# A change to a kernel

A Trainium2 kernel in raw Bass for eight cores. Each change is traced through the code before it is run; then its result is given, and at the end why.

## The inputs

From the reference program:

~~~python
kernel_name = 'mk_flamingo_gated_d4_seqx_r8_5a6b1c'
~~~

The reference program's inputs, by name, type and shape, before any split over the cores:

~~~text
x: float32 [8, 56, 256]
ctx_2048: float32 [8, 1500, 256]
mask_BxS2_ik0: int32 [8, 1500]
mask_BxS2_bf1: bool [8, 1500]
g_xattn: float32 [4]
g_ffn: float32 [4]
L0_xattn_Wq: float32 [256, 256]
L0_xattn_bq: float32 [256]
L0_xattn_Wk: float32 [256, 256]
L0_xattn_bk: float32 [256]
L0_xattn_Wv: float32 [256, 256]
L0_xattn_bv: float32 [256]
L0_xattn_Wo: float32 [256, 256]
L0_xattn_bo: float32 [256]
L0_xattn_ln_gamma: float32 [256]
L0_xattn_ln_beta: float32 [256]
L0_xattn_residual_scale: float32 []
L0_ffn_w_gate_router: float32 [8, 256]
L0_ffn_w_gate_proj: float32 [8, 96, 256]
L0_ffn_w_up_proj: float32 [8, 96, 256]
L0_ffn_w_down_proj: float32 [8, 256, 96]
L1_xattn_Wq: float32 [256, 256]
L1_xattn_Wk: float32 [256, 64]
L1_xattn_Wv: float32 [256, 64]
L1_xattn_Wo: float32 [256, 256]
L1_ffn_gate_w: float32 [32, 256]
L1_ffn_Wg: float32 [32, 96, 256]
L1_ffn_Wu: float32 [32, 96, 256]
L1_ffn_Wd: float32 [32, 256, 96]
L2_xattn_Wq: float32 [256, 256]
L2_xattn_Wg: float32 [256, 256]
L2_xattn_bg: float32 [256]
L2_xattn_Wkv: float32 [512, 256]
L2_xattn_Wo: float32 [256, 256]
L2_ffn_W_router: float32 [256, 8]
L2_ffn_We_gate: float32 [8, 256, 176]
L2_ffn_We_up: float32 [8, 256, 176]
L2_ffn_We_down: float32 [8, 176, 256]
L2_ffn_Ws_gate: float32 [256, 352]
L2_ffn_Ws_up: float32 [256, 352]
L2_ffn_Ws_down: float32 [352, 256]
L3_xattn_Wq: float32 [256, 256]
L3_xattn_bq: float32 [256]
L3_xattn_Wkv: float32 [256, 512]
L3_xattn_bkv: float32 [512]
L3_xattn_Wp: float32 [256, 256]
L3_xattn_bp: float32 [256]
L3_ffn_wa: float32 [256, 16]
L3_ffn_rg: float32 [16, 256, 128]
L3_ffn_rgb: float32 [16, 128]
L3_ffn_rw1: float32 [16, 256, 128]
L3_ffn_rb1: float32 [16, 128]
L3_ffn_rw2: float32 [16, 128, 256]
L3_ffn_rb2: float32 [16, 256]
L3_ffn_sg: float32 [2, 256, 128]
L3_ffn_sgb: float32 [2, 128]
L3_ffn_sw1: float32 [2, 256, 128]
L3_ffn_sb1: float32 [2, 128]
L3_ffn_sw2: float32 [2, 128, 256]
L3_ffn_sb2: float32 [2, 256]
~~~

## The kernel

This version passes the check below. Parts that the changes do not touch are left out, as marked.

~~~python
import math
import numpy as np
import concourse.bass as bass
from concourse import mybir
from contextlib import ExitStack
FP32 = mybir.dt.float32
BF16 = mybir.dt.bfloat16
U32 = mybir.dt.uint32
# ... lines 9 to 14 stand in the diff
X_AXIS = mybir.AxisListType.X
XY_AXES = mybir.AxisListType.XY
N_CORES = 8
B, S, D = 8, 56, 256
TP = 64
P2 = 2 * TP
T = 1500
KP, KN = 125, 12
KC = 500
H, HD = 16, 16
# ... lines 25 to 28 left out
def wait(engine, semaphore, value):
    if value > 0:
        engine.wait_ge(semaphore, value)
# ... lines 32 to 36 left out
    def sb(self, name, shape, dt=FP32):
        return (self.region or self.kept).enter_context(self.nc.sbuf_tensor(name, shape, dt))
    def sem(self, name):
        return self.kept.enter_context(self.nc.semaphore(name))
# ... lines 41 to 54 left out
    def sb(self, name, shape, dt=FP32):
        return self.stack.enter_context(self.P.nc.sbuf_tensor(f"{self.name}_{name}", shape, dt))
    def free(self):
        self.stack.close()
class Setup:
    def __init__(self, P):
        self.P = P
        P.x, P.xn = P.sb("x", [P2, D]), P.sb("xn", [P2, D])
        P.xnT = P.sb("xnT", [128, KT, P2])
        P.norm_stats, P.norm_mean_var = P.sb("norm_stats", [P2, 6]), P.sb("norm_mean_var", [P2, 2])
        P.norm_var_eps, P.norm_sd, P.norm_rstd = P.sb("norm_var_eps", [P2, 1]), P.sb("norm_sd", [P2, 1]), P.sb("norm_rstd", [P2, 1])
# ... lines 66 to 78 left out
    def sync(self, sp):
        P = self.P
        sp.dma_start(P.ctxT[:], P.dram["own_ctxT"].rearrange("(c p) t -> p c t", p=128)).then_inc(P.ctx_loaded, 16)
        sp.dma_start(P.x[:], P.dram["x"]).then_inc(P.x_loaded, 16)
        sp.dma_start(P.ident[:], P.dram["ident"]).then_inc(P.consts_loaded, 16)
        sp.dma_start(self.raw[:], P.dram["raw_gates"]).then_inc(P.consts_loaded, 16)
        sp.dma_start(P.consts[:], P.dram["consts"]).then_inc(P.consts_loaded, 16)
        sp.dma_start(P.pair_sum[:], P.dram["pair_sum"]).then_inc(P.consts_loaded, 16)
# ... lines 87 to 99 left out
class Norm:
    def __init__(self, P, stage, bridge=(0, 0, None)):
        self.P, self.n, self.bridge = P, stage + 1, bridge
        self.turned = [P.ps[:, 7 - c, 0:P2] for c in range(KT)]
# ... lines 104 to 123 left out
    def copy(self, act):
        P, nc, n = self.P, self.P.nc, self.n
        act.wait_ge(P.norm_turned, n)
        nc.scalar.activation(P.xnT[:, 1, :], self.turned[1], ACT.Copy).then_inc(P.xnT_ready, 1)
    def tensor(self, pe):
        self.turn(pe)
        self.P.keep_busy(self.bridge[1], self.bridge[2])
        pe.wait_ge(self.P.xnT_ready, 2 * self.n)
    def turn(self, pe):
        P, nc, n = self.P, self.P.nc, self.n
        pe.wait_ge(P.consts_loaded, 4 * 16)
        P.keep_busy(self.bridge[0], self.bridge[2])
        pe.wait_ge(P.norm_xn, n)
        for c in range(KT):
            last = nc.tensor.transpose(self.turned[c], P.xn[:, c * 128:(c + 1) * 128], P.ident[:])
        last.then_inc(P.norm_turned, 1)
class Weights:
    SHARED, EARLY_RING, LATE_RING = 4, 9, 7
    W_IN, W_DOWN = 2 * KT * 256, 2 * D
    def __init__(self, P, early_pairs):
        self.P, self.early_pairs = P, early_pairs
        P.weights = self
# ... lines 146 to 150 left out
        sb = self.P.sb
# ... lines 152 to 154 left out
    def allocate_late(self, keys, x3):
        shaped = lambda w_in, w_down: (w_in.rearrange("p (t c n) -> p t c n", t=2, c=KT), w_down.rearrange("p (t d) -> p t d", t=2))
        self.keys, self.x3 = keys, x3
        self.late.append(shaped(keys.wkv[:].rearrange("p c n -> p (c n)"), keys.bkv[:]))
        for r in range(2):
            at, end = r * (self.W_IN + self.W_DOWN), (r + 1) * (self.W_IN + self.W_DOWN)
            self.late.append(shaped(x3.early_free[:, at:at + self.W_IN], x3.early_free[:, at + self.W_IN:end]))
    def buffers(self, g):
        r, _ = self.place(g)
        return (self.early if g < self.early_pairs else self.late)[r]
    def place(self, g):
        if g < self.early_pairs:
# ... lines 167 to 175 stand in the diff
            if g >= self.early_pairs:
                through = max(self.early_pairs, g - self.LATE_RING + 1)
                if r == self.SHARED:
                    sp.wait_ge(self.keys.row_ready, 1)
                elif r == self.SHARED + 1:
                    sp.wait_ge(self.x3.score_done, self.x3.EARLY_FREE)
            wait(sp, P.up_done, through)
            wait(sp, P.down_done, through)
            w_in, w_down = self.buffers(g)
            sp.dma_start(w_in[:, :, :, 0:2 * F], P.dram[f"f{ffn.k}_w_in"][i]).then_inc(P.w_loaded[r], 16)
            sp.dma_start(w_down[0:F], P.dram[f"f{ffn.k}_w_down"][i]).then_inc(P.w_loaded[r], 16)
class Ffn:
    UP_BANKS, LEAD = (0, 1, 7, 5), 2
    UP_RING = len(UP_BANKS)
    def __init__(self, P, k, first, E, n, F, routing, per, biased=False):
# ... lines 191 to 194 left out
        sb = lambda name, shape, dt=FP32: P.sb(f"f{k}_{name}", shape, dt)
# ... lines 196 to 200 left out
        if k == 0:
            P.ffn_loaded = P.sem("ffn_loaded")
            P.router_done, P.logits_ready, P.exp_ready = P.sem("router_done"), P.sem("logits_ready"), P.sem("exp_ready")
            P.act_done, P.h_done, P.turn_done, P.hT_done = P.sem("act_done"), P.sem("h_done"), P.sem("turn_done"), P.sem("hT_done")
            P.acc_ready, P.comb_done = P.sem("acc_ready"), P.sem("comb_done")
            P.wT_wanted, P.wT_done, P.wT_ready = P.sem("wT_wanted"), P.sem("wT_done"), P.sem("wT_ready")
        if k == 0:
            P.act_g, P.h, P.hT, P.acc = P.sb("act_g", [P2, 2, 128]), P.sb("h", [P2, 2, 128]), P.sb("hT", [128, 2, P2]), P.sb("acc", [P2, D])
            P.route = P.sb("route", [P2, 4, 32])
            P.top, P.top_at, P.top_at_f = P.sb("top", [P2, 8]), P.sb("top_at", [P2, 8], U32), P.sb("top_at_f", [P2, 8])
            P.share, P.row_sums = P.sb("share", [P2, 2]), P.sb("row_sums", [P2, 3])
            P.w_blk, P.w_pair, P.w_blkT = P.sb("w_blk", [P2, 32]), P.sb("w_pair", [P2, 16]), P.sb("w_blkT", [32, P2])
# ... lines 213 to 218 left out
        self.turn_ps = [P.ps[0:F, 2 + b, 0:P2] for b in range(2)]
        self.acc_ps, self.comb_ps = P.ps[:, 4, 0:D], P.ps[:, 5, 0:D]
        self.logits_ps, self.wT_ps = P.ps[:, 6, 0:E], P.ps[0:n, 6, 128:128 + P2]
# ... lines 222 to 227 left out
    def tensor(self, pe):
# ... lines 229 to 236 left out
        def up(i):
            g = self.first + i
            r, lap = P.weights.place(g)
            w_in, _ = P.weights.buffers(g)
            pe.wait_ge(P.w_loaded[r], 32 * lap)
            wait(pe, P.h_done, g - self.UP_RING + 1)
# ... lines 243 to 252 left out
        def turn(i):
            g = self.first + i
            pe.wait_ge(P.h_done, g + 1)
            wait(pe, P.hT_done, g - 1)
            nc.tensor.transpose(self.turn_ps[i % 2], self.h[:, i % 2, :], P.ident[:]).then_inc(P.turn_done, 1)
        def down(i):
            g = self.first + i
            pe.wait_ge(P.hT_done, g + 1)
            _, w_down = P.weights.buffers(g)
# ... lines 262 to 280 left out
    def scalar(self, act):
# ... lines 282 to 285 left out
        if self.routing == "softmax_of_top":
            nc.scalar.activation(self.share[:, 1:2], self.share[:, 0:1], ACT.Exp).then_inc(P.exp_ready, 1)
        elif self.routing == "sigmoid":
            nc.scalar.activation(self.probs[:], self.logits[:], ACT.Sigmoid).then_inc(P.exp_ready, 1)
        else:
            nc.scalar.activation(self.probs[:], self.logits[:], ACT.Exp).then_inc(P.exp_ready, 1)
        P.load_table(gate_function)
        def gate(i):
            g = self.first + i
            act.wait_ge(P.up_done, g + 1)
            wait(act, P.h_done, g - 1)
            nc.scalar.activation(self.act_g[:, i % 2, :], self.up_ps[i % self.UP_RING][:, 0:F], gate_function).then_inc(P.act_done, 1)
        def take(i):
            g = self.first + i
            act.wait_ge(P.turn_done, g + 1)
            wait(act, P.down_done, g - 1)
            nc.scalar.activation(self.hT[:, i % 2, :], self.turn_ps[i % 2], ACT.Copy).then_inc(P.hT_done, 1)
# ... lines 303 to 307 left out
    def vector(self, dve):
# ... lines 309 to 311 left out
        for i in range(self.n // 2):
            g = self.first + i
            dve.wait_ge(P.act_done, g + 1)
            wait(dve, P.turn_done, g - 1)
# ... lines 316 to 329 left out
    def route(self, dve):
# ... lines 331 to 379 left out
        by_copy = self.w_blk[:].rearrange("p (i t) -> p i t", t=2)
# ... lines 381 to 400 left out
class Xattn0:
    HH, HQ, VW, NB, RING = 8, 4, 32, 4, 3
    def __init__(self, P):
        self.P = P
        self.norm = Norm(P, 0)
        sb, sem = lambda name, *a: P.sb("x0_" + name, *a), lambda name: P.sem("x0_" + name)
# ... lines 407 to 415 left out
        self.score_done, self.clip_done, self.exp_done, self.pv_done = sem("score_done"), sem("clip_done"), sem("exp_done"), sem("pv_done")
        self.num_done, self.den_done, self.taken, self.o_done = sem("num_done"), sem("den_done"), sem("taken"), sem("o_done")
        self.var_ready, self.std_ready = sem("var_ready"), sem("std_ready")
        self.score_ps = [P.ps[:, 3 + 2 * p:5 + 2 * p, :] for p in range(2)]
        self.out_ps = P.ps[:, 7, :]
# ... lines 421 to 446 left out
        last = u - self.RING
# ... lines 448 to 451 left out
    def tensor(self, pe, next_layer):
# ... lines 453 to 473 left out
        def scores(n):
            wait(pe, self.clip_done, n - 1)
# ... lines 476 to 480 left out
            last.then_inc(self.score_done, 1)
        def weigh(n):
            pe.wait_ge(self.exp_done, n + 1)
            for head in range(H):
                g, k = head % self.NB, head // self.NB
                h, r, a = head // self.HH, head // self.HQ % 2, head % self.HQ
                last = nc.tensor.matmul(self.out_ps[self.VW * g:self.VW * (g + 1), k * S:(k + 1) * S], self.v[:, n, head, :],
                                        self.probs[n % 2][:, r, h * self.HQ + a, :], start=(n == 0), stop=(n == KN - 1),
                                        skip_group_check=True)
            last.then_inc(self.pv_done, 1)
# ... lines 491 to 528 left out
    def scalar(self, act, next_layer):
# ... lines 530 to 539 left out
        for h in range(2):
            act.wait_ge(self.q_done, h + 1)
            nc.scalar.activation(self.qT[:, h, :], self.score_ps[h][:, 0, 0:S], ACT.Identity, bias=self.bq[:, h:h + 1]).then_inc(self.q_ready, 1)
        act.wait_ge(self.scale_ready, 1)
        for n in range(KN):
            act.wait_ge(self.clip_done, n + 1)
            wait(act, self.pv_done, n - 1)
            nc.scalar.activation(self.probs[n % 2][:], self.clipped[n % 2][:], ACT.Exp, bias=self.ebias[:, n:n + 1],
                                 scale=self.escale[:, n:n + 1]).then_inc(self.exp_done, 1)
# ... lines 549 to 554 left out
    def vector(self, dve, next_layer):
# ... lines 556 to 570 left out
        for n in range(KN):
            dve.wait_ge(self.score_done, n + 1)
            wait(dve, self.exp_done, n - 1)
            nc.vector.tensor_scalar(self.clipped[n % 2][:].rearrange("p h a q -> p h (a q)"), self.score_ps[n % 2][0:KP, :, 0:self.HH * S], -200.0, 200.0,
                                    ALU.max, ALU.min).then_inc(self.clip_done, 1)
        dve.wait_ge(self.pv_done, KN)
        nc.vector.tensor_copy(self.num[:], self.out_ps[:, 0:self.NB * S]).then_inc(self.num_done, 1)
# ... lines 578 to 584 left out
        nc.vector.tensor_tensor(self.oT[:, :, 0:S], self.num[:].rearrange("p (k q) -> p k q", q=S),
                                self.unit[:].rearrange("p (k q) -> p k q", q=S), ALU.mult).then_inc(self.taken, 1)
# ... lines 587 to 599 left out
class Xattn1:
    G, HG, GD, VW, MASKED, HIDDEN = 4, 4, 64, 32, -2.0 ** 100, -80.0
    PAIRS = 8
# ... lines 603 to 605 left out
    def __init__(self, P):
        self.P = P
        self.norm = Norm(P, 2)
        sb, sem = lambda name, *a: P.sb("x1_" + name, *a), lambda name: P.sem("x1_" + name)
# ... lines 610 to 620 left out
        self.score_done, self.exp_done, self.pv_done = sem("score_done"), sem("exp_done"), sem("pv_done")
        self.num_done, self.den_done, self.out_taken, self.o_done = sem("num_done"), sem("den_done"), sem("out_taken"), sem("o_done")
        self.shift_ps, self.out_ps, self.den_ps = P.ps[:, 6, 0:2 * P2], P.ps[:, 7, 0:self.WQ], P.ps[:, 7, 256:256 + self.WQ]
# ... lines 624 to 642 left out
    def project(self, pe, c3):
# ... lines 644 to 647 left out
        keys = slice(c3 * KC, (c3 + 1) * KC)
        for c in range(KT):
            nc.tensor.matmul(P.ps[:, 1 + c3, 0:KC], self.wk[:, c, :], P.ctxT[:, c, keys], start=(c == 0), stop=False)
        nc.tensor.matmul(P.ps[:, 1 + c3, 0:KC], self.k_pick[:], self.k_rows[:, keys], start=False, stop=True).then_inc(self.proj_done, 1)
    def take_projection(self, act, c3):
        P, nc = self.P, self.P.nc
        act.wait_ge(self.proj_done, c3 + 1)
        nc.scalar.activation(self.kx[:, c3 * KC:(c3 + 1) * KC], P.ps[:, 1 + c3, 0:KC], ACT.Copy).then_inc(self.proj_taken, 1)
# ... lines 656 to 677 left out
    def tensor(self, pe):
# ... lines 679 to 686 left out
        for u in range(2 * self.THIRDS * self.G):
            g, c3, t = u % self.G, u // self.G % self.THIRDS, u // self.G // self.THIRDS
            rows = slice(g * 32, (g + 1) * 32)
            if u % 2 == 0:
                wait(pe, self.max_done, u // 2 - 3)
            nc.tensor.matmul(self.bank(u), self.qx[rows, t * P2:(t + 1) * P2], self.kx[rows, c3 * KC:(c3 + 1) * KC], start=True, stop=True).then_inc(self.first_done, 1)
# ... lines 693 to 698 left out
        def scores(u):
            n, half = divmod(u, 2)
            wait(pe, self.exp_done, u - 2)
# ... lines 702 to 706 left out
            last.then_inc(self.score_done, 1)
        def weigh(n):
            pe.wait_ge(self.exp_done, 2 * n + 2)
            for g in range(self.G):
                last = nc.tensor.matmul(self.out_ps[self.VW * g:self.VW * (g + 1), :], self.v[:, n, g, :], self.probs[n % 2][:, g, :],
                                        start=(n == 0), stop=(n == KN - 1), skip_group_check=True)
            last.then_inc(self.pv_done, 1)
# ... lines 714 to 729 left out
    def scalar(self, act):
# ... lines 731 to 733 left out
        for u in range(2 * KN):
            n, half = divmod(u, 2)
            act.wait_ge(self.score_done, u + 1)
            wait(act, self.pv_done, n - 1)
            nc.scalar.activation(self.probs[n % 2][:, 2 * half:2 * half + 2, :], P.ps[0:KP, 2 * (u % 3):2 * (u % 3) + 2, 0:self.WQ], ACT.Exp,
                                 bias=self.ebias[:, n:n + 1], scale=self.escale[:, n:n + 1]).then_inc(self.exp_done, 1)
    def vector(self, dve):
# ... lines 741 to 756 left out
        dve.wait_ge(self.pv_done, KN)
        nc.vector.tensor_copy(self.num[:], self.out_ps).then_inc(self.num_done, 1)
# ... lines 759 to 764 left out
class Xattn2:
    RING = 3
    N_LOADS = 6
    def __init__(self, P):
        self.P = P
        self.norm = Norm(P, 4)
        sb, sem = lambda name, *a: P.sb("x2_" + name, *a), lambda name: P.sem("x2_" + name)
# ... lines 772 to 775 left out
        self.kv_done, self.low_done, self.relu_done, self.exp_done = (sem(n) for n in ("kv_done", "low_done", "relu_done", "exp_done"))
# ... lines 777 to 781 left out
        self.out_ps = P.ps[:, 5, 0:4 * TP].rearrange("p (h w t) -> p h w t", h=2, w=2)
# ... lines 783 to 797 left out
    def tensor(self, pe):
# ... lines 799 to 801 left out
        def project(n):
            wait(pe, self.v_done, n - 1)
            wait(pe, self.low_done, n - 1)
# ... lines 805 to 817 left out
        for bank, weights, done in ((self.q_ps, self.wq, self.q_done), (self.gate_ps, self.wg, self.gate_done)):
# ... lines 819 to 839 left out
    def scalar(self, act):
# ... lines 841 to 844 left out
        nc.scalar.activation(self.eq[:], self.lq[:], ACT.Exp).then_inc(self.q_exp, 1)
        for n in range(KN):
            r = n % self.RING
            act.wait_ge(self.kv_done, n + 1)
            wait(act, self.fk_done, n - 2)
            nc.scalar.activation(self.pos[r][:], self.k_ps[n % 2], ACT.Relu).then_inc(self.relu_done, 1)
            act.wait_ge(self.low_done, n + 1)
            nc.scalar.activation(self.ek[r][:], self.low[r][:], ACT.Exp).then_inc(self.exp_done, 1)
# ... lines 853 to 857 left out
    def vector(self, dve):
# ... lines 859 to 867 left out
        def features(n):
            r = n % self.RING
            dve.wait_ge(self.relu_done, n + 1)
            dve.wait_ge(self.exp_done, n + 1)
            wait(dve, self.sum_done, n - 2)
            nc.vector.tensor_tensor(self.fk[r][:], self.pos[r][:], self.ek[r][:], ALU.add).then_inc(self.fk_done, 1)
        for n in range(KN):
            r = n % self.RING
            dve.wait_ge(self.kv_done, n + 1)
            wait(dve, self.sum_done, n - 2)
            nc.vector.tensor_copy(self.vx[r][:, :, 0:128], self.v_ps[n % 2].rearrange("p (h d) -> p h d", h=2)).then_inc(self.v_done, 1)
            wait(dve, self.exp_done, n - 2)
# ... lines 880 to 898 left out
class Queries3:
    PAIRS = H // 2
# ... lines 901 to 905 left out
        sb, sem = lambda name, *a: P.sb("q3_" + name, *a), lambda name: P.sem("q3_" + name)
# ... lines 907 to 912 left out
        sb = lambda name, *a: P.sb("q3_" + name, *a)
# ... lines 914 to 929 left out
    def turn(self, pe):
        P, nc = self.P, self.P.nc
        pe.wait_ge(self.parts_done, 1)
        pe.wait_ge(P.ident16_ready, 1)
        turned = self.turn_ps.rearrange("p (n t) -> p n t", t=TP)
        for p in range(self.PAIRS):
            for t in range(2):
                last = nc.tensor.transpose(turned[:, 2 * p + t, :], self.q_parts[:, p].rearrange("p x d -> p (x d)"), P.ident16[0:TP, 0:TP])
        last.then_inc(self.turned, 1)
# ... lines 939 to 956 left out
    def spread(self, dve):
        P, nc = self.P, self.P.nc
        dve.wait_ge(self.turned, 1)
        nc.vector.tensor_tensor(self.qS[:], self.turn_ps.rearrange("p (n t) -> p n t", t=P2),
                                self.pair_mask[:].unsqueeze(1).broadcast_to([self.ROWS, self.PAIRS, P2]), ALU.mult).then_inc(self.qS_ready, 1)
class Keys3:
    TILES = 6
    SLABS = B * KN // TILES
    ROWS = TILES * KP
    PAIRS = B * KN // 2
# ... lines 967 to 969 left out
    def __init__(self, P, queries):
        self.P, self.queries = P, queries
        sb, sem = lambda name, *a: P.sb("k3_" + name, *a), lambda name: P.sem("k3_" + name)
        self.wkv, self.bkv = sb("wkv", [128, KT, 2 * D]), sb("bkv", [128, 2 * D])
        self.v_scale = sb("v_scale", [128, 2])
        self.row = sb("row", [KP, D])
# ... lines 976 to 980 left out
        self.turn_done, self.part0_done, self.rest_done = sem("turn_done"), sem("part0_done"), sem("rest_done")
# ... lines 982 to 997 left out
        self.steps = [w[:].bitcast(BF16) for w in self.whole]
# ... lines 999 to 1009 left out
    def sync(self, sp, first_keys):
        def load(s):
            r = s % self.CTX_RING
            wait(sp, self.kv_done, self.TILES * (s - self.CTX_RING + 1))
            sp.dma_start(self.ctx[r][:], self.P.dram["all_ctxT"][s].rearrange("p (c t) -> p c t", c=KT)).then_inc(self.ctx_in[r], 16)
        def store(s):
            for x, done in enumerate((self.part0_done, self.part1_done, self.part2_done)):
                sp.wait_ge(done, 2 * s + 2)
                sp.dma_start(self.kT_dram[x, :, s * self.ROWS:(s + 1) * self.ROWS].rearrange("(h p) t -> p h t", p=128),
                             self.part[x][:].rearrange("p h a n -> p h (a n)")).then_inc(self.stored[x], 16)
        sp.wait_ge(self.P.x_done, 6)
        for s in range(self.CTX_RING):
            load(s)
        for s in range(self.SLABS):
            if s >= 1 and s + self.CTX_RING - 1 < self.SLABS:
                load(s + self.CTX_RING - 1)
            if s >= self.LAG:
                store(s - self.LAG)
        for s in range(self.SLABS - self.LAG, self.SLABS - 1):
            store(s)
        first_keys(sp)
        store(self.SLABS - 1)
    def tensor(self, pe):
# ... lines 1033 to 1049 left out
        def turn(s, h):
            if h == 0:
                pe.wait_ge(self.khat_done, s + 1)
            wait(pe, self.part0_done, 2 * s + h)
            wait(pe, self.rest_done, 2 * s + h)
            for j in range(self.TILES):
                last = nc.tensor.transpose(self.turn_ps[:, j // 3, (j % 3) * KP:(j % 3 + 1) * KP],
                                           self.k[s % self.K_RING][:, j, h * 128:(h + 1) * 128], P.ident[0:KP, 0:KP])
            last.then_inc(self.turn_done, 1)
# ... lines 1059 to 1088 left out
    def scalar(self, act):
        P, nc = self.P, self.P.nc
        def seed(q):
            wait(act, self.kv_taken, q - self.PAIR_RING + 1)
            nc.scalar.activation(self.kv_ps[q % self.PAIR_RING], self.bkv[0:KP].unsqueeze(1).broadcast_to([KP, 2, 2 * D]), ACT.Copy).then_inc(self.seeded, 1)
        def take(q):
            s, i = divmod(q, self.TILES // 2)
            act.wait_ge(self.kv_done, 2 * q + 2)
            if i == 0:
                wait(act, self.turn_done, 2 * (s - self.K_RING + 1))
            nc.scalar.activation(self.k[s % self.K_RING][:, 2 * i:2 * i + 2, :], self.kv_ps[q % self.PAIR_RING][:, :, 0:D], ACT.Copy)
            nc.scalar.activation(self.v32[:, 2 * q:2 * q + 2, :], self.kv_ps[q % self.PAIR_RING][:, :, D:2 * D], ACT.Copy).then_inc(self.kv_taken, 1)
        def first_part(s, h):
            act.wait_ge(self.turn_done, 2 * s + h + 1)
            wait(act, self.stored[0], 16 * s)
            nc.scalar.activation(self.part[0][:, h], self.turn_ps, ACT.Copy).then_inc(self.part0_done, 1)
        def second_part(s, h):
            act.wait_ge(self.rest_done, 2 * s + h + 1)
            wait(act, self.stored[1], 16 * s)
            nc.scalar.activation(self.part[1][:, h], self.rest[h][:], ACT.Copy).then_inc(self.part1_done, 1)
# ... lines 1109 to 1112 left out
        self.queries.norm.root(act, ACT.Exp)
        act.wait_ge(self.marked, 2)
        seed(2)
        for q in range(self.PAIRS):
            s, i = divmod(q, self.TILES // 2)
# ... lines 1118 to 1122 left out
            if q + self.PAIR_RING < self.PAIRS:
# ... lines 1124 to 1133 left out
    def wide(self, t):
        return t[:].unsqueeze(2).broadcast_to([KP, self.TILES * H, HD])
    def gpsimd(self, pool):
        P, nc = self.P, self.P.nc
        def last_part(s):
            for h in range(2):
                pool.wait_ge(self.part1_done, 2 * s + h + 1)
                wait(pool, self.stored[2], 16 * s)
                nc.gpsimd.tensor_tensor(self.part[2][:, h], self.rest[h][:], self.part[1][:, h], ALU.subtract).then_inc(self.part2_done, 1)
        for s in range(self.SLABS):
            pool.wait_ge(self.steps_done, s + 1)
            nc.gpsimd.tensor_tensor(self.heads(self.k[s % self.K_RING][:]), self.wide(self.scale[s % 2]), self.heads(self.steps[s % 2]), ALU.mult)\
# ... lines 1146 to 1150 left out
    def vector(self, dve):
        P, nc, link = self.P, self.P.nc, self.P.link
        def largest(s):
            link(nc.vector.tensor_reduce(self.row[:], self.v32[:, s * self.TILES:(s + 1) * self.TILES, :].rearrange("p n d -> p d n"), X_AXIS, ALU.max,
                                         apply_absolute_value=True))
            link(nc.vector.tensor_tensor(self.vmax[:], self.vmax[:], self.row[:], ALU.max))
        def scales(s):
            r = s % 2
            dve.wait_ge(self.kv_taken, self.TILES // 2 * (s + 1))
            wait(dve, self.khat_done, s - 1)
# ... lines 1161 to 1163 left out
        def steps(s):
            link(nc.vector.tensor_tensor(self.heads(self.whole[s % 2][:]), self.heads(self.k[s % self.K_RING][:]), self.wide(self.inv[s % 2]), ALU.mult))
            nc.vector.tensor_copy(self.steps[s % 2], self.whole[s % 2][:]).then_inc(self.steps_done, 1)
        def rest(s, h):
            dve.wait_ge(self.part0_done, 2 * s + h + 1)
            wait(dve, self.part2_done, 2 * (s - 1) + h + 1)
# ... lines 1170 to 1173 left out
        for s in range(self.SLABS):
# ... lines 1175 to 1177 left out
            steps(s)
# ... lines 1179 to 1183 left out
        nc.vector.tensor_copy(self.row[:, 0:1], self.vmax[:, 0:1]).then_inc(self.vmax_turned, 1)
# ... lines 1185 to 1188 left out
        link(nc.vector.tensor_reduce(self.v_scale[:], self.vscale_ps[:, 0:2 * KP].rearrange("p (h t) -> p h t", h=2), X_AXIS, ALU.max))
        link(nc.vector.tensor_scalar(self.v_scale[:], self.v_scale[:], 1.0 / 127.0, 1e-8, ALU.mult, ALU.max))
        link(nc.vector.reciprocal(self.vinv[:], self.v_scale[:]))
# ... lines 1192 to 1195 left out
        nc.vector.tensor_copy(self.row[:], self.vscale_ps[0:KP, 256:256 + D]).then_inc(self.row_ready, 1)
class Xattn3:
    PAIRS = H // 2
    CHUNK = 1000
    NC = B * T // CHUNK
    TILES, SPARE = CHUNK // KP, 128 - KP
# ... lines 1202 to 1207 stand in the diff
    EARLY_FREE = PAIRS * NC - NC + SLOT
    ROWS = 3 * 2 * HD
    def __init__(self, P, queries, keys):
        self.P, self.queries, self.keys = P, queries, keys
        sb, sem = lambda name, *a: P.sb("x3_" + name, *a), lambda name: P.sem("x3_" + name)
        self.wp, self.bp = sb("wp", [128, KT, D]), sb("bp", [128, D])
        self.loaded = sem("loaded")
        self.v_scaled, self.v8_done, self.v8_by_pool = sem("v_scaled"), sem("v8_done"), sem("v8_by_pool")
        self.k_loaded = [sem(f"k_loaded{r}") for r in range(self.K_SLOTS)]
# ... lines 1217 to 1222 stand in the diff
        self.score_ps = [P.ps[:, 2 + 2 * r:4 + 2 * r, 0:KC] for r in range(2)]
        self.turn_ps = P.ps[:, 6, :].bitcast(BF16).rearrange("p (n t) -> p n t", t=P2)
        self.turned_steps = P.ps[0:KP, 6, :].bitcast(U16).rearrange("p (n a t) -> p n a t", a=2, t=TP)
        self.sums_ps = P.ps[:, 7, 0:self.HALF * 2 * S].rearrange("p (b t) -> p b t", b=self.HALF)
        self.out_ps = P.ps[:, 0, 0:2 * 2 * S].rearrange("p (h t) -> p h t", h=2)
    def allocate_maxima(self):
        sb = lambda name, *a: self.P.sb("x3_" + name, *a)
        self.largest, self.bias, self.m = sb("largest", [P2, 2, 2 * self.NC]), sb("bias", [P2, 2]), sb("m", [P2, 1])
    def allocate(self):
        P, keys = self.P, self.keys
        s = Scratch(P, "x3")
        width = self.SLOT * self.CHUNK
        keys_ring = s.sb("kS", [128, self.K_SLOTS * width], BF16)
        self.kS = [keys_ring[0:self.ROWS, r * width:(r + 1) * width] for r in range(self.K_SLOTS)]
        last_first = (self.PAIRS - 1) * self.NC // self.SLOT % self.K_SLOTS
        free = self.K_SLOTS - self.NC // self.SLOT
        self.early_free = keys_ring[:, (last_first - free) * width:(last_first + 1) * width].bitcast(FP32)
# ... lines 1240 to 1247 stand in the diff
        self.o_half, self.oT = s.sb("o_half", [128, 2, TP]), s.sb("oT", [128, 2, TP])
        self.delta = P.acc
        s.free()
    def early_loads(self, sp):
        dram = self.P.dram
        sp.dma_start(self.wp[:], dram["x3_wp"].rearrange("(c p) n -> p c n", p=128)).then_inc(self.loaded, 16)
        sp.dma_start(self.bp[:], dram["x3_bp"]).then_inc(self.loaded, 16)
# ... lines 1255 to 1267 stand in the diff
        for x in range(3):
            sp.dma_start(self.kS[r][x * 2 * HD:(x + 1) * 2 * HD, :],
                         self.keys.kT_dram[x, p * 2 * HD:(p + 1) * 2 * HD, c * self.CHUNK:(c + self.SLOT) * self.CHUNK]).then_inc(self.k_loaded[r], 16)
    def sync_first(self, sp):
        sp.wait_ge(self.keys.kv_done, B * KN)
        sp.wait_ge(self.keys.steps_done, self.keys.SLABS)
        needed = -(-self.FIRST_SLOTS * self.SLOT * self.CHUNK // self.keys.ROWS)
        for x in range(3):
            sp.wait_ge(self.keys.stored[x], 16 * needed)
        for u in range(self.FIRST_SLOTS):
            self.load(sp, u)
    def tensor(self, pe):
# ... lines 1280 to 1282 left out
        pe.wait_ge(self.keys.row_ready, 1)
        def scores(bank, g, k):
            slot, at = self.kS[g // self.SLOT % self.K_SLOTS], g % self.SLOT * self.CHUNK + k * KC
            return nc.tensor.matmul(bank, self.queries.qS[:, g // self.NC, :], slot[:, at:at + KC], start=True, stop=True)
        def first(g, k):
            u = g // self.SLOT
            if g % self.SLOT == 0 and k == 0:
                pe.wait_ge(self.k_loaded[u % self.K_SLOTS], 48 * (u // self.K_SLOTS + 1))
            wait(pe, self.max_done, 2 * g + k - (3 if g <= self.NC else 1))
            scores(self.first_bank(g, k), g, k).then_inc(self.first_done, 1)
        def second(g):
            wait(pe, self.exp_done, g - 1)
            if g == 0:
                pe.wait_ge(self.max_done, 2 * self.NC)
            for k in range(2):
                last = scores(self.score_ps[g % 2][:, k, :], g, k)
# ... lines 1299 to 1319 stand in the diff
            pe.wait_ge(self.sums_taken, h + 1)
            pe.wait_ge(self.pick_ready, 1)
            for b in range(self.HALF):
                last = nc.tensor.matmul(self.out_ps[b * 2 * HD:(b + 1) * 2 * HD, h], self.pick[:], self.sums_by_group[:, h, b], start=(h == 0), stop=True,
                                        skip_group_check=True)
            last.then_inc(self.added, 1)
        chunks = self.PAIRS * self.NC
        for g in range(self.AHEAD):
            for k in range(2):
                first(g, k)
# ... lines 1330 to 1343 stand in the diff
            if g == chunks - self.NC // 2:
                pe.wait_ge(self.max_done, 2 * chunks)
                add_groups(0)
        weigh(chunks - 1)
        P.keep_busy(self.BRIDGE, 1)
        add_groups(1)
        P.keep_busy(self.BRIDGE, 1)
        pe.wait_ge(self.out_taken, 1)
        turned = P.ps[:, 3, 0:2 * 128].rearrange("p (h d) -> p h d", h=2)
        for h in range(2):
# ... lines 1354 to 1367 left out
    def scalar(self, act):
        P, nc = self.P, self.P.nc
        def exponential(g):
            p, c = divmod(g, self.NC)
# ... lines 1372 to 1389 stand in the diff
        wait(engine, self.v8_by_pool, g + 1 - by_vector)
    def gpsimd(self, pool):
        P, nc = self.P, self.P.nc
        pool.wait_ge(self.keys.row_ready, 1)
        for g in range(self.PAIRS * self.NC):
            p, c = divmod(g, self.NC)
            if g >= 2:
                self.wait_rounded(pool, g - 2)
            nc.gpsimd.tensor_tensor(self.v_steps[g % 2][:], self.keys.v32[:, c * self.TILES:(c + 1) * self.TILES, p * 2 * HD:(p + 1) * 2 * HD],
                                    self.keys.row[:, p * 2 * HD:(p + 1) * 2 * HD].unsqueeze(1).broadcast_to([KP, self.TILES, 2 * HD]), ALU.mult)\
                .then_inc(self.v_scaled, 1)
            if g % self.BY_VECTOR != 0:
                pool.wait_ge(self.v_scaled, g + 1)
                nc.gpsimd.tensor_scalar(self.v8[:, c * self.TILES:(c + 1) * self.TILES, p, :], self.v_steps[g % 2][:], ROUND, -ROUND, ALU.add, ALU.add)\
                    .then_inc(self.v8_by_pool, 1)
    def vector(self, dve):
        P, nc, link = self.P, self.P.nc, self.P.link
        def first(g):
            p, c = divmod(g, self.NC)
# ... lines 1409 to 1411 left out
            if c == self.NC - 1:
                dve.wait_ge(self.max_done, 2 * g + 2)
                link(nc.vector.tensor_reduce(self.m[:], self.largest[:, p % 2, :], X_AXIS, ALU.max, negate=True))
                link(nc.vector.tensor_tensor(self.m[:], self.m[:], self.queries.pair_scale[:, p:p + 1], ALU.mult))
# ... lines 1416 to 1424 stand in the diff
        def rounded_values(g):
            p, c = divmod(g, self.NC)
            if g % self.BY_VECTOR != 0:
                return
            dve.wait_ge(self.v_scaled, g + 1)
            nc.vector.tensor_scalar(self.v8[:, c * self.TILES:(c + 1) * self.TILES, p, :], self.v_steps[g % 2][:], ROUND, -ROUND, ALU.add, ALU.add)\
                .then_inc(self.v8_done, 1)
        chunks = self.PAIRS * self.NC
        dve.wait_ge(self.keys.row_ready, 1)
        for g in range(self.AHEAD):
            first(g)
            if self.AHEAD - 2 - self.V_AHEAD <= g < self.AHEAD - 2:
                rounded_values(g - self.AHEAD + 2 + self.V_AHEAD)
        dve.wait_ge(self.keys.part2_done, 2 * self.keys.SLABS)
# ... lines 1439 to 1446 stand in the diff
            if g + self.V_AHEAD < chunks:
# ... lines 1448 to 1453 stand in the diff
            link(nc.vector.tensor_scalar(self.rden[:, :, t], self.den[:], P.half_mask[:, t:t + 1], None, ALU.mult))
        by_copy = self.out[:].rearrange("p h (a t) -> p h a t", a=2)
        nc.vector.memset(by_copy[:, :, :, S:], 0.0)
# ... lines 1457 to 1463 stand in the diff
                                self.rden[:].rearrange("p n t -> p (n t)").unsqueeze(2).broadcast_to([P2, H, HD]), ALU.mult).then_inc(self.o_ready, 1)
        dve.wait_ge(self.o_turned, 1)
        back = P.ps[:, 1, 0:2 * 128].rearrange("p (h t) -> p h t", h=2)
        link(nc.vector.tensor_copy(self.o_half[:], back[:, :, 0:TP]))
# ... lines 1468 to 1471 left out
def build_program(nc, dram, out):
    P = Program(nc, dram, out)
    with P.kept:
# ... lines 1475 to 1479 left out
        f3 = Ffn(P, 3, 30, 16, 18, 128, "sigmoid", 1, biased=True)
        weights = Weights(P, f3.first)
        queries = Queries3(P)
        keys = Keys3(P, queries)
        x3 = Xattn3(P, queries, keys)
        with ExitStack() as P.region:
            P.ctxT = P.sb("ctxT", [128, KT, T])
            x0, x1, x2 = Xattn0(P), Xattn1(P), Xattn2(P)
            weights.allocate_early()
# ... lines 1489 to 1492 left out
        with ExitStack() as P.region:
            keys.allocate_values()
            queries.allocate()
            x3.allocate_maxima()
            keys.allocate()
            x3.allocate()
            weights.allocate_late(keys, x3)
        P.region = None
        stored = P.sem("stored")
        with nc.Block() as block:
            @block.sync
            def _(sp):
                setup.sync(sp)
                x0.early_loads(sp)
                f0.early_loads(sp)
                keys.early_loads(sp)
                for stage in (x1, f1, x2, f2, queries, x3, f3):
                    stage.early_loads(sp)
# ... lines 1511 to 1518 stand in the diff
            @block.tensor
            def _(pe):
                x0.tensor(pe, x1)
# ... lines 1522 to 1526 left out
                keys.tensor(pe)
                x3.tensor(pe)
                f3.tensor(pe)
            @block.scalar
            def _(act):
# ... lines 1532 to 1538 left out
                keys.scalar(act)
                x3.scalar(act)
                f3.scalar(act)
            @block.vector
            def _(dve):
# ... lines 1544 to 1550 left out
                f3.split_bias(dve)
                keys.vector(dve)
                x3.vector(dve)
                f3.vector(dve)
            @block.gpsimd
            def _(pool):
# ... lines 1557 to 1559 left out
                keys.gpsimd(pool)
                x3.gpsimd(pool)
def laid_out(i, core):
# ... lines 1563 to 1572 left out
    tile[0:S] = i["x"][core]
# ... lines 1574 to 1598 left out
    def pairs(a):
# ... lines 1600 to 1603 left out
    d["f0_w_down"] = pairs(tr(i["L0_ffn_w_down_proj"]))
    d["f1_router"] = i["L1_ffn_gate_w"].T
    d["f1_w_in"] = gate_up(tr(i["L1_ffn_Wg"]), tr(i["L1_ffn_Wu"]))
    d["f1_w_down"] = pairs(tr(i["L1_ffn_Wd"]))
# ... lines 1608 to 1615 left out
    d["f2_w_down"] = pairs(np.concatenate([i["L2_ffn_We_down"].reshape(-1, F, D), i["L2_ffn_Ws_down"].reshape(-1, F, D)]))
# ... lines 1617 to 1662 left out
~~~

## The check

Each version is built for the chip and then run in the instruction-level simulator with its race detector on. The run must end, and the outputs must be finite and agree with the reference within bounds. A version can fail by a data race, a semaphore race, a deadlock, NaN or inf, wrong values, a read of memory that it has not written, or a refusal by the build. The simulator fills memory that was never written with NaN and refuses most reads of bytes that still belong to an earlier tile.

## Change 1, to the kernel above

~~~diff
--- before.py
+++ after.py
@@ -9,6 +9,7 @@
 I32 = mybir.dt.int32
 U8 = mybir.dt.uint8
 U16 = mybir.dt.uint16
+FP16 = mybir.dt.float16
 I16 = mybir.dt.int16
 ALU = mybir.AluOpType
 ACT = mybir.ActivationFunctionType
@@ -167,9 +168,9 @@
             return g % self.EARLY_RING, g // self.EARLY_RING + 1
         r, lap = (g - self.early_pairs) % self.LATE_RING, (g - self.early_pairs) // self.LATE_RING + 1
         return r, lap + len(range(r, self.early_pairs, self.EARLY_RING))
-    def sync(self, sp, ffn):
+    def sync(self, sp, ffn, pairs=None):
         P = self.P
-        for i in range(ffn.n // 2):
+        for i in pairs or range(ffn.n // 2):
             g, F = ffn.first + i, ffn.F
             r, _ = self.place(g)
             through = g - self.EARLY_RING + 1
@@ -1202,6 +1203,7 @@
     AHEAD = NC + 2
     BRIDGE = 5
     GROUPS, HALF = 4, PAIRS // 2
+    DMA_EVERY, DMA_AT, STEP = 3, 1, 2.0 ** -24
     V_AHEAD, BY_SCALAR, BY_VECTOR = 3, 3, 4
     K_SLOTS, SLOT = 9, 2
     FIRST_SLOTS = 4
@@ -1217,6 +1219,7 @@
         self.first_done, self.max_done, self.bias_ready = sem("first_done"), sem("max_done"), sem("bias_ready")
         self.score_done, self.exp_done, self.spare_clear = sem("score_done"), sem("exp_done"), sem("spare_clear")
         self.pick_ready, self.sums_taken, self.added = sem("pick_ready"), sem("sums_taken"), sem("added")
+        self.turned_by_dma = sem("turned_by_dma")
         self.turn_done, self.copied, self.pv_done = sem("turn_done"), sem("copied"), sem("pv_done")
         self.out_taken, self.out_turned, self.o_ready, self.o_turned, self.oT_ready, self.o_done = (
             sem(n) for n in ("out_taken", "out_turned", "o_ready", "o_turned", "oT_ready", "o_done"))
@@ -1240,8 +1243,10 @@
         self.v8 = keys.values[0:KP].bitcast(BF16).rearrange("p (n h x d) -> p n h x d", h=self.PAIRS, x=2, d=2 * HD)[:, :, :, 0, :]
         self.v_steps = [s.sb(f"v_steps{r}", [KP, self.TILES, 2 * HD]) for r in range(2)]
         self.steps = [s.sb(f"steps{r}", [P2, self.CHUNK + self.SPARE], U16) for r in range(2)]
-        self.r8T = [s.sb(f"r8T{r}", [KP, self.TILES, 2, S], BF16) for r in range(2)]
-        self.out, self.o = s.sb("out", [P2, 2, 128]), s.sb("o", [P2, 2, 128])
+        self.tiled, self.tiledT = s.sb("tiled", [P2, self.TILES, 128], U16), s.sb("tiledT", [128, self.TILES, P2], U16)
+        self.r8T = [s.sb(f"r8T{r}", [KP, self.TILES, 2, S], U16) for r in range(2)]
+        self.out = s.sb("out", [P2, 2, 128])
+        self.o = self.out
         self.sums_by_group, self.pick = s.sb("sums_by_group", [P2, 2, self.HALF, 2 * S]), s.sb("pick", [P2, 2 * HD])
         self.sums, self.den = s.sb("sums", [P2, self.PAIRS, self.NC]), s.sb("den", [P2, self.PAIRS])
         self.rden = s.sb("rden", [P2, self.PAIRS, 2])
@@ -1255,13 +1260,31 @@
     N_LOADS = 2
     def first_bank(self, g, k):
         return self.P.ps[:, 2 * (g % 2 if g < self.NC else 0) + k, 0:KC]
-    def sync(self, sp):
+    def sync(self, sp, next_weights):
         for x in range(3):
             sp.wait_ge(self.keys.stored[x], 16 * self.keys.SLABS)
         sp.wait_ge(self.keys.row_ready, 1)
-        for u in range(self.FIRST_SLOTS, self.PAIRS * self.NC // self.SLOT):
-            wait(sp, self.score_done, self.SLOT * (u - self.K_SLOTS + 1))
+        slots, chunks = self.PAIRS * self.NC // self.SLOT, self.PAIRS * self.NC
+        for u in range(self.FIRST_SLOTS, self.K_SLOTS):
             self.load(sp, u)
+        sp.wait_ge(self.spare_clear, 3)
+        for g in range(chunks):
+            if self.by_dma(g):
+                sp.wait_ge(self.exp_done, g + 1)
+                wait(sp, self.pv_done, g - self.DMA_EVERY + 1)
+                sp.dma_start(self.tiledT[:], self.tiled[:].rearrange("p n t -> p (n t)"), transpose=True).then_inc(self.turned_by_dma, 16)
+            u = self.K_SLOTS + g // self.SLOT
+            if g % self.SLOT == self.SLOT - 1 and u < slots:
+                sp.wait_ge(self.score_done, g + 1)
+                self.load(sp, u)
+            if g == self.EARLY_FREE:
+                next_weights(sp)
+    def by_dma(self, g):
+        return g % self.DMA_EVERY == self.DMA_AT
+    def by_matmul(self, g):
+        return g - (g + 2) // 3
+    def chunk_of(self, j):
+        return j + (j + 1) // 2
     def load(self, sp, u):
         r = u % self.K_SLOTS
         p, c = divmod(u * self.SLOT, self.NC)
@@ -1299,21 +1322,26 @@
             last.then_inc(self.score_done, 1)
         def turn(g):
             pe.wait_ge(self.exp_done, g + 1)
-            pe.wait_ge(self.spare_clear, 2)
-            wait(pe, self.copied, g)
-            bits = self.steps[g % 2][:].bitcast(BF16)
+            pe.wait_ge(self.spare_clear, 3)
+            wait(pe, self.copied, self.by_matmul(g))
+            bits = self.steps[self.by_matmul(g) % 2][:].bitcast(BF16)
             for i in range(self.TILES):
                 last = nc.tensor.transpose(self.turn_ps[:, i, :], bits[:, i * KP:i * KP + 128], P.ident16[:])
             last.then_inc(self.turn_done, 1)
         def weigh(g):
             p, c = divmod(g, self.NC)
             self.wait_rounded(pe, g)
-            pe.wait_ge(self.copied, g + 1)
+            if self.by_dma(g):
+                pe.wait_ge(self.turned_by_dma, 16 * (g // self.DMA_EVERY + 1))
+                counts = self.tiledT[0:KP].bitcast(FP16).rearrange("p n (a t) -> p n a t", a=2)[:, :, :, 0:S]
+            else:
+                pe.wait_ge(self.copied, self.by_matmul(g) + 1)
+                counts = self.r8T[self.by_matmul(g) % 2][:].bitcast(FP16)
             if g == self.HALF * self.NC:
                 pe.wait_ge(self.sums_taken, 1)
             for i in range(self.TILES):
                 row = i % self.GROUPS * 2 * HD
-                last = nc.tensor.matmul(self.sums_ps[row:row + 2 * HD, p % self.HALF], self.v8[:, c * self.TILES + i, p, :], self.r8T[g % 2][:, i].rearrange("p a t -> p (a t)"),
+                last = nc.tensor.matmul(self.sums_ps[row:row + 2 * HD, p % self.HALF], self.v8[:, c * self.TILES + i, p, :], counts[:, i],
                                         start=(c == 0 and i < self.GROUPS), stop=(c == self.NC - 1 and i >= self.TILES - self.GROUPS), skip_group_check=True)
             last.then_inc(self.pv_done, 1)
         def add_groups(h):
@@ -1330,14 +1358,17 @@
             if g >= self.AHEAD - 2:
                 second(g - self.AHEAD + 2)
         for g in range(chunks):
-            turn(g)
+            if not self.by_dma(g):
+                turn(g)
             if g + self.AHEAD < chunks:
                 first(g + self.AHEAD, 0)
             if g + 2 < chunks:
                 second(g + 2)
             else:
                 P.keep_busy(2, 1)
-            if g >= 1:
+            if g >= 2 and self.by_dma(g - 2):
+                weigh(g - 2)
+            if g >= 1 and not self.by_dma(g - 1):
                 weigh(g - 1)
             if g + self.AHEAD < chunks:
                 first(g + self.AHEAD, 1)
@@ -1372,18 +1403,25 @@
             if c == 0:
                 act.wait_ge(self.bias_ready, p + 1)
             act.wait_ge(self.score_done, g + 1)
-            wait(act, self.turn_done, g - 1)
-            nc.scalar.activation(self.steps[g % 2][:, 0:self.CHUNK].rearrange("p (k n) -> p k n", k=2), self.score_ps[g % 2], ACT.Exp, bias=self.bias[:, p % 2:p % 2 + 1],
+            if self.by_dma(g):
+                wait(act, self.turned_by_dma, 16 * (g // self.DMA_EVERY))
+                steps = self.tiled[:].rearrange("p (k n) t -> p k n t", k=2)[:, :, :, 0:KP]
+            else:
+                wait(act, self.turn_done, self.by_matmul(g) - 1)
+                steps = self.steps[self.by_matmul(g) % 2][:, 0:self.CHUNK].rearrange("p (k n t) -> p k n t", k=2, t=KP)
+            nc.scalar.activation(steps, self.score_ps[g % 2].rearrange("p k (n t) -> p k n t", t=KP), ACT.Exp, bias=self.bias[:, p % 2:p % 2 + 1],
                                  scale=self.queries.pair_scale[:, p:p + 1], accum_out=self.sums[:, p, c:c + 1]).then_inc(self.exp_done, 1)
         chunks = self.PAIRS * self.NC
         exponential(0)
         for g in range(chunks):
             if g + 1 < chunks:
                 exponential(g + 1)
-            if g % self.BY_SCALAR == 0:
-                act.wait_ge(self.turn_done, g + 1)
-                wait(act, self.pv_done, g - 1)
-                nc.scalar.activation(self.r8T[g % 2][:], self.turned_steps[:, :, :, 0:S], ACT.Copy).then_inc(self.copied, 1)
+            j = self.by_matmul(g)
+            if not self.by_dma(g) and j % self.BY_SCALAR == 0:
+                act.wait_ge(self.turn_done, j + 1)
+                if j >= 2:
+                    act.wait_ge(self.pv_done, self.chunk_of(j - 2) + 1)
+                nc.scalar.activation(self.r8T[j % 2][:], self.turned_steps[:, :, :, 0:S], ACT.Copy).then_inc(self.copied, 1)
     def wait_rounded(self, engine, g):
         by_vector = g // self.BY_VECTOR + 1
         engine.wait_ge(self.v8_done, by_vector)
@@ -1416,9 +1454,11 @@
                 wait(dve, self.exp_done, self.NC * (p - 1))
                 nc.vector.tensor_scalar(self.bias[:, p % 2:p % 2 + 1], self.m[:], math.log(255.0), None, ALU.add).then_inc(self.bias_ready, 1)
         def copied(g):
-            dve.wait_ge(self.turn_done, g + 1)
-            wait(dve, self.pv_done, g - 1)
-            nc.vector.tensor_copy(self.r8T[g % 2][:], self.turned_steps[:, :, :, 0:S]).then_inc(self.copied, 1)
+            j = self.by_matmul(g)
+            dve.wait_ge(self.turn_done, j + 1)
+            if j >= 2:
+                dve.wait_ge(self.pv_done, self.chunk_of(j - 2) + 1)
+            nc.vector.tensor_copy(self.r8T[j % 2][:], self.turned_steps[:, :, :, 0:S]).then_inc(self.copied, 1)
         def taken(h):
             dve.wait_ge(self.pv_done, (h + 1) * self.HALF * self.NC)
             nc.vector.tensor_copy(self.sums_by_group[:, h], self.sums_ps).then_inc(self.sums_taken, 1)
@@ -1439,8 +1479,9 @@
         nc.vector.tensor_reduce(self.pick[:], P.ident[:].rearrange("p (j d) -> p d j", d=2 * HD), X_AXIS, ALU.add).then_inc(self.pick_ready, 1)
         for r in range(2):
             nc.vector.memset(self.steps[r][:, self.CHUNK:], 0).then_inc(self.spare_clear, 1)
+        nc.vector.memset(self.tiled[:, :, KP:], 0).then_inc(self.spare_clear, 1)
         for g in range(chunks):
-            if g % self.BY_SCALAR != 0:
+            if not self.by_dma(g) and self.by_matmul(g) % self.BY_SCALAR != 0:
                 copied(g)
             if g == self.HALF * self.NC:
                 taken(0)
@@ -1448,6 +1489,7 @@
                 rounded_values(g + self.V_AHEAD)
             if g + self.AHEAD < chunks:
                 first(g + self.AHEAD)
+        dve.wait_ge(self.exp_done, chunks)
         link(nc.vector.tensor_reduce(self.den[:], self.sums[:], X_AXIS, ALU.add))
         link(nc.vector.reciprocal(self.den[:], self.den[:]))
         for t in range(2):
@@ -1457,7 +1499,7 @@
         taken(1)
         dve.wait_ge(self.added, 2)
         for h in range(2):
-            last = nc.vector.tensor_scalar(by_copy[:, h, :, 0:S], self.out_ps[:, h].rearrange("p (a t) -> p a t", a=2), self.keys.v_scale[:, h:h + 1], None, ALU.mult)
+            last = nc.vector.tensor_scalar(by_copy[:, h, :, 0:S], self.out_ps[:, h].rearrange("p (a t) -> p a t", a=2), self.keys.v_scale[:, h:h + 1], 1.0 / self.STEP, ALU.mult, ALU.mult)
         last.then_inc(self.out_taken, 1)
         dve.wait_ge(self.out_turned, 1)
         nc.vector.tensor_tensor(self.o[:].rearrange("p h (n e) -> p (h n) e", e=HD), P.ps[:, 3, 0:2 * 128].rearrange("p (n e) -> p n e", e=HD),
@@ -1511,8 +1553,8 @@
                 for f in (f0, f1, f2):
                     weights.sync(sp, f)
                 keys.sync(sp, x3.sync_first)
-                x3.sync(sp)
-                weights.sync(sp, f3)
+                x3.sync(sp, lambda sp: weights.sync(sp, f3, range(weights.LATE_RING)))
+                weights.sync(sp, f3, range(weights.LATE_RING, f3.n // 2))
                 sp.wait_ge(P.x_done, 9)
                 sp.dma_start(out, P.x[0:S, :]).then_inc(stored, 16)
                 sp.wait_ge(stored, 16)
~~~

### Trace

1. The diff, hunk by hunk.
 - `FP16` is added.
 - `weights.sync` takes optional `pairs`.
 - `DMA_EVERY, DMA_AT, STEP = 3, 1, 2**-24` are added.
 - Semaphore `turned_by_dma` is added.
 - Buffers `tiled` and `tiledT` (U16) are added, `r8T` becomes U16, and `o` aliases `out`.
 - `x3.sync` gets a per-chunk loop with a transposing DMA, the key loads, and `next_weights` at `EARLY_FREE`. The helpers `by_dma`, `by_matmul` and `chunk_of` are added.
 - PE `turn` and `weigh` use two routes, and the main loop delays `weigh` of DMA chunks by one more trip.
 - ScalarE `exponential` and its copy are re-indexed.
 - VectorE `copied` is re-indexed, a third `spare_clear` memset is added, there is a new wait on `exp_done`, and a factor `1.0 / self.STEP` is applied.
 - The f3 weight loads are split in two.

2. Constants. `NC` = 8*1500/1000 = 12, `PAIRS` = 8, chunks = 96, `TILES` = 8, `SPARE` = 3, `AHEAD` = 14, `HALF` = 4, slots = 48, `EARLY_FREE` = 96-12+2 = 86.

3. Do the index helpers agree? `by_matmul(g) = g - (g+2)//3` gives 0,0,1,2,2,3,4 for g = 0..6, which is the number of PE-turned chunks before g. `chunk_of(j) = j + (j+1)//2` gives 0,2,3,5,6 for j = 0..4, which inverts it. At g = 95, j = 95-32 = 63 and `chunk_of(61)` = 92. The helpers are sound.

4. Are `tiled` and `tiledT` guarded? ScalarE writes `tiled` for g = 1 with no wait and for g = 4 after `turned_by_dma >= 16`, so DMA 1 has landed. The DMA waits `exp_done, g + 1`, and before the loop `spare_clear, 3`, so the three spare columns are written. The memset covers `[:, :, KP:]` and the activation `0:KP`, which are disjoint. The DMA at g = 4 waits pv_done >= 2, so chunk 1 was weighed before `tiledT` is overwritten. PE waits 16*(g//3+1): 16 for g = 1, 32 for g = 4. Only one of these DMAs can be in flight, so the sixteen partial increments cannot mix.

5. Operand legality. The transpose is issued from SP, is 2-byte, goes SBUF to SBUF and has 128 partitions, which fits the Trainium skill's DMA page. No other transposing stream is printed. The two new buffers take 2048 bytes each per partition and one 1024-byte buffer goes, so growth is about 3 KiB. The total cannot be formed. `counts[:, i]` is [125, 2, 56] against an output of [32, 112]. Both hold 112 elements, but whether the builder accepts the two forms is not shown.

6. Scale. An integer n stored as U16 and read as fp16 is n*2^-24, for n up to 255. `1.0 / self.STEP` in the last `tensor_scalar` restores it. Both routes now use the same scale, since `r8T` copies U16 to U16. `self.den` still comes from `sums` of the activation, which do not carry the factor. The Trainium skill does not say how PE treats fp16 subnormals.

7. Key loads. Slot u = 9 loads at SP trip g = 1 after score_done >= 2, the old value 2*(9-9+1). At the end, u = 47 loads at g = 77 after 78, again the old value. PE needs the slot for `first(g+14, 0)` at trip g, and SP issues that load at about trip g-3, which needs exp g-3 and pv_done of about g-5. PE trips already behind supply both, so there is no cycle here.

8. Early weights. At g = 86 SP calls `next_weights` for pairs 30..36. The late buffers in `early_free` start at key slot 3 and reach slot 6 (42 % 9), whose last readers are chunks 84 and 85. `score_done >= 86` covers them, and the SP trip at 85 already waited exp_done >= 86. Pairs 37 and 38 follow after the loop. The range is complete: 7 + 2 = 9.

9. `o = out`. VectorE writes `o` after `out_turned`, so the PE reads of `out` are over. The new `exp_done, chunks` wait precedes the sum over `sums`. This place closes.

10. PE order of `weigh`. The loop reads `if g >= 2 and self.by_dma(g - 2): weigh(g - 2)` and `if g >= 1 and not self.by_dma(g - 1): weigh(g - 1)`.
 - First trips: g = 1 weighs 0. g = 2 weighs nothing. g = 3 weighs 1 and 2. g = 4 weighs 3. g = 5 weighs nothing. g = 6 weighs 4 and 5.
 - A middle trip: g = 48 weighs 46 (46 % 3 = 1) and 47. Order is kept, and `taken(0)` gets its 48.
 - Copy waits match: VectorE's copy for chunk 5 (j = 3) waits pv_done >= 3, met at trip 3.

11. Do the last trips drain everything? g = 93 weighs 91 and 92. g = 94: `by_dma(92)` is false since 92 % 3 = 2, and `weigh(93)` runs. g = 95: `by_dma(93)` is false since 93 % 3 = 0, and chunk 94 has 94 % 3 = 1, so `not self.by_dma(94)` is false. Nothing is weighed. The loop ends at 95. The trip g = 96 that would weigh chunk 94 does not exist.

12. Does the tail weigh it? The printed line directly after the loop is unchanged: `weigh(chunks - 1)`, chunk 95 alone. The hunk covers old lines 1330 to 1343, and the following lines are printed without a gap, so no other call stands there. Before the change trip 95 weighed chunk 94 itself. Now it is never weighed.

13. Consequence. `pv_done` is incremented once per `weigh`: 94 times in the loop (chunks 0..93) and once after it, 95 in all. VectorE's `taken(1)` waits `(h + 1) * self.HALF * self.NC` = 2*4*12 = 96. It never passes, so `sums_taken` stays 1, and PE's `add_groups(1)` waits `sums_taken, 2` for ever. VectorE would next wait `added, 2`. Could an earlier wait break first? The ScalarE copy of chunk 95 needs pv_done >= 93, met by `weigh(92)`, and the `weigh(95)` waits are met. SP's DMA at g = 94 waits pv_done >= 92, also met. The stop comes at `taken(1)`.

14. Weighing. Buffer guards, slot releases and scale close in the printed lines. The matmul operand form and subnormal handling remain minor unknowns. The missing `weigh(94)` holds on every schedule and leaves a count of 95 against a wait for 96. The forecast is that VectorE and PE stop waiting near the end of the third attention stage.

Verdict before the run: it deadlocks (chance of passing: 3 in 100).

### Result

The version deadlocked.

~~~text
DeadlockException: Deadlock detected!
simulate(): machine quiescent with 24 timeline(s) still parked — deadlock:
  core 0 I-4767: parked on SemWait { wait: SyncWait { sync_type: semaphore, id: 184, ant_name: Some("x3_sums_taken"), wait_mode: sem_ge_imm, wait_value: Some(2), wait_reg: None }, receive_overhead_ns: 12 }
  core 0 I-6181: parked on SemWait { wait: SyncWait { sync_type: semaphore, id: 107, ant_name: Some("norm_var"), wait_mode: sem_ge_imm, wait_value: Some(8), wait_reg: None }, receive_overhead_ns: 8 }
  core 0 I-646: parked on SemWait { wait: SyncWait { sync_type: semaphore, id: 135, ant_name: Some("up_done"), wait_mode: sem_ge_imm, wait_value: Some(31), wait_reg: None }, receive_overhead_ns: 0 }
  core 0 I-7855: parked on SemWait { wait: SyncWait { sync_type: semaphore, id: 189, ant_name: Some("x3_pv_done"), wait_mode: sem_ge_imm, wait_value: Some(96), wait_reg: None }, receive_overhead_ns: 7 }
[cut]
~~~

## Trying a fix

Steps 11 to 13 found this fault: `weigh(94)` is never issued. The message's `x3_pv_done` wait for 96 is `taken(1)`, and its `x3_sums_taken` wait for 2 is `add_groups(1)`. The message is cut. A repair must weigh chunk 94 before chunk 95, after the loop.

~~~diff
--- before.py
+++ after.py
@@ -1376,4 +1376,5 @@
                 pe.wait_ge(self.max_done, 2 * chunks)
                 add_groups(0)
+        weigh(chunks - 2)
         weigh(chunks - 1)
         P.keep_busy(self.BRIDGE, 1)
~~~

The added call waits `turned_by_dma` for 16 * 32 = 512, which the 32 transposing DMAs for chunks 1 to 94 supply. The last of them needs only `pv_done` 92, so no cycle arises, and `pv_done` reaches 96 with the sums in order. No space is added. What remains is what the deadlock hid: the output values through the fp16 subnormals, the reuse of `out`, and f3's use of the early weight loads. These close on the printed lines, so a pass is likely. Chance of passing: 86 in 100.

The patched version passed the check.

The run confirms the count of 96 and outputs within bounds in the simulator; the patched version was not run on a chip. The patch cures the fault and gives up no part of the change. "must weigh chunk 94 before chunk 95, after the loop" is too strong: trip 95 could weigh it. "needs only `pv_done` 92" omits `exp_done` 95. Printed lines do not settle the fp16 subnormals.

## Why change 1 failed

The deciding rule is the code's own count: a wait for 96 cannot pass with 95 increments. Before the change, the loop weighed every chunk one trip later, so trip 95 took chunk 94 and the single call after the loop took the last chunk. Chunk 94 goes by DMA, so its delay of two trips falls on a trip 96 that does not exist; trip 95 or the tail has to take it as well. A chip would hang too, since the Trainium skill's page on debugging hangs lists an unsatisfiable semaphore wait as a cause.

The trace in hindsight. The forecast was right, by the true cause, and steps 11 to 13 decided it.

Step 3 says too much: `by_matmul(g)` is the number of PE-turned chunks before g only where g is itself turned by PE. For g = 1 and g = 4 it gives 0 and 2, while 1 and 3 such chunks come before. The code uses the value for PE-turned chunks alone, so the helpers are still sound there.

Step 8 is loose in one figure: "whose last readers are chunks 84 and 85" holds for slot 6 only; slots 3 to 5 were last read by chunks 78 to 83. The conclusion stands, since `score_done` of 86 covers those too.

Step 10 names the wrong engine in "VectorE's copy for chunk 5 (j = 3)": j % `BY_SCALAR` is 0 there, so ScalarE makes that copy. The wait, `pv_done` of 3, is the same on both engines and is met at trip 3. Step 14's "third attention stage" is `Xattn3`, the fourth when counted from `Xattn0`.

The doubt about the form of `counts[:, i]` is settled for the builder and simulator, because the patched version keeps it and passes. Subnormal fp16 on the chip stays open (not run).

To carry over. When a software-pipelined loop delays some items by an extra trip, list which items the last trips and the tail after the loop handle, and compare the total of increments with the largest wait.
